# A change to a kernel

A Trainium2 kernel in raw Bass. Each change is traced through the code before it is run; then its result is given, and at the end why.

## The inputs

From the reference program:

~~~python
kernel_name = 'mk_perceiver_d1_seqx_r4_7b1e54'
~~~

The reference program's inputs, by name, type and shape:

~~~text
x: float32 [32, 32, 256]
ctx_1024: float32 [32, 257, 256]
mask_1x1xSxS2_ik1: int32 [1, 1, 32, 257]
L0_xattn_Wq: float32 [256, 256]
L0_xattn_bq: float32 [256]
L0_xattn_Wk: float32 [256, 256]
L0_xattn_bk: float32 [256]
L0_xattn_Wv: float32 [256, 256]
L0_xattn_bv: float32 [256]
L0_xattn_Wo: float32 [256, 256]
L0_xattn_bo: float32 [256]
L0_attn_W_Q: float32 [256, 256]
L0_attn_W_K: float32 [256, 256]
L0_attn_W_V: float32 [256, 256]
L0_attn_W_O: float32 [256, 256]
L0_ffn_router_w: float32 [256, 8]
L0_ffn_w0_kernel: float32 [8, 256, 1368]
L0_ffn_w1_kernel: float32 [8, 256, 1368]
L0_ffn_wo_kernel: float32 [8, 1368, 256]
~~~

## The kernel

This version passes the check below. Parts that the changes do not touch are left out, as marked.

~~~python
from contextlib import ExitStack
import concourse.bass as bass
from concourse import mybir
F32 = mybir.dt.float32
F32R = mybir.dt.float32r
I32 = mybir.dt.int32
ALU = mybir.AluOpType
ACT = mybir.ActivationFunctionType
X = mybir.AxisListType.X
P = 128
B, S, D = 32, 32, 256
SC = 257
NH, DH = 16, 16
KH = D // P
BT = P // S
TT = B // BT
HG = P // S
G = NH // HG
E, CAP = 8, 32
HF = 1368
HT = -(-HF // P)
SL = TT * CAP
# ... lines 23 to 29 stand in the diff
    ident = np.eye(P)
    before = (p[:, None] < p[None, :])
    freq = np.float32(10000.0) ** (np.float32(-2.0) * np.arange(DH // 2, dtype=np.float32) / np.float32(DH))
    angle = (p % S).astype(np.float32)[:, None] * freq
    cos, sin = np.cos(angle), np.sin(angle)
# ... lines 35 to 42 stand in the diff
def build(nc, x, ctx_in, mask, weights, xbq, xbk, xbv, xbo, router, w0, w1, wo, table, out):
    with ExitStack() as stack:
        program(nc, stack, x, ctx_in, mask, weights, xbq, xbk, xbv, xbo, router, w0, w1, wo, table, out)
def program(nc, stack, x, ctx_in, mask, weights, xbq, xbk, xbv, xbo, router, w0, w1, wo, table, out):
    def sb(name, shape, dt=F32, scope=stack):
        return scope.enter_context(nc.sbuf_tensor(name, shape, dt))
    def f(ap):
        return ap.bitcast(F32)
    tab = sb("tab", [P, NC_])
    at = [0]
    def column(n):
        at[0] += n
# ... lines 55 to 61 stand in the diff
    WT_lo = sb("WT_lo", [P, 8, KH, D], F32R)
    x_sb = sb("x_sb", [P, TT, D])
    O_all = sb("O_all", [P, TT, D])
    stat_all = sb("stat_all", [P, TT, NH, 2])
# ... lines 66 to 69 left out
    router_sb = sb("router_sb", [P, KH, E])
    C_all = sb("C_all", [P, TT, E * CAP])
    XT_hi = sb("XT_hi", [P, KH, E, SL], F32R)
    XT_lo = sb("XT_lo", [P, KH, E, SL], F32R)
    early = ExitStack()
    mask_i = sb("mask_i", [P, SC], I32, early)
    mask_add = sb("mask_add", [P, SC], scope=early)
    QT = sb("QT", [P, KH, TT * P], scope=early)
    KLT = sb("KLT", [P, KH, B], scope=early)
    ctx_raw = sb("ctx_raw", [P, 4, KH, D], scope=early)
# ... lines 80 to 92 left out
    ctxT_hi = sb("ctxT_hi", [P, 2, KH, 2 * P], F32R, early)
    ctxT_lo = sb("ctxT_lo", [P, 2, KH, 2 * P], F32R, early)
    KT = sb("KT", [P, 2, KH, SC + 1], scope=early)
    V = sb("V", [P, 4, 2, D], scope=early)
    Qb = sb("Qb", [P, 2, KH, HG, S], scope=early)
    Sc = sb("Sc", [P, 2, G, SC + 1], scope=early)
    Pr = sb("Pr", [P, 2, G, SC + 1], scope=early)
    nmax = sb("nmax", [P, 2, G], scope=early)
    PT = sb("PT", [P, 2, 2, G, P], scope=early)
    rinv = sb("rinv", [P, NH], scope=early)
    Ot = sb("Ot", [P, D], scope=early)
    OT_hi, OT_lo = sb("OT_hi", [P, KH, P], F32R, early), sb("OT_lo", [P, KH, P], F32R, early)
    ln_bn = {w: sb("ln_bn" + w, [P, 6], scope=early) for w in "bc"}
    ln_mv = {w: sb("ln_mv" + w, [P, 2], scope=early) for w in "bc"}
    ln_r = {w: sb("ln_r" + w, [P, 1], scope=early) for w in "bc"}
    y1, y2 = sb("y1", [P, D], scope=early), sb("y2", [P, D], scope=early)
# ... lines 109 to 127 stand in the diff
    RW = 3
    W01_hi, W01_lo = sb("W01_hi", [P, RW, 2, KH, P], F32R), sb("W01_lo", [P, RW, 2, KH, P], F32R)
    act = sb("act", [P, 3, SL])
# ... lines 131 to 137 left out
    bk = [bank[:, i, :] for i in range(8)]
    names = """const_in x_in bias_in last_in router_in mask_in xbo_done
        ones_set maskb_set ln1_stats ln1_var ln1_rstd ln1_done
        first_made first_act first_dve
        ctx_turned ctx_hi ctx_lo k_made v_made k_ready kl_ready v_ready qb_ready s_made s_read
# ... lines 143 to 152 stand in the diff
    w_in = [stack.enter_context(nc.semaphore(f"w_in{i}")) for i in range(8)]
    ctx_in_sem = [stack.enter_context(nc.semaphore(f"ctx_in{i}")) for i in range(4)]
    CH = [(0, 4), (4, 8), (8, HT)]
# ... lines 156 to 167 left out
    slots = [("bias", 0)] + [("w", i) for i in range(8)] + [("xT", c) for c in range(4)] + [("q", c) for c in range(4)]
# ... lines 169 to 181 left out
    def exists(n, count):
        return not isinstance(n, int) or 0 <= n < count
    def beyond(n, least):
        return not isinstance(n, int) or n >= least
    def one(n):
        return slice(n, n + 1) if isinstance(n, int) else bass.ds(n, 1)
    def tile_of(array, t):
        return array[:, one(t), :].rearrange("p a n -> p (a n)")
# ... lines 190 to 200 left out
    def wait_freed(eng, name, e, t, ring):
        if t >= ring:
            eng.wait_ge(sm[name], HT * (e + 1) + t - ring + 1)
        else:
            before_ = max(z for z in range(HT) if z % ring == t % ring)
# ... lines 206 to 212 stand in the diff
        sp.dma_start(tab[:, :], table).then_inc(sm["const_in"], 16)
        for i in range(8):
            sp.dma_start(w_raw[:, i, :, :], weights[i].rearrange("(o p) n -> p o n", p=P)).then_inc(w_in[i], 16)
            if i == 0:
                sp.dma_start(x_sb[:, :, :], x.rearrange("(j b) s d -> (b s) j d", b=BT)).then_inc(sm["x_in"], 16)
        sp.dma_start(last_raw[:, :], ctx_in[:, SC - 1, :]).then_inc(sm["last_in"], 16)
        for h in range(HG):
            sp.dma_start(mask_i[h * S:(h + 1) * S, :], mask[0, 0]).then_inc(sm["mask_in"], 16)
        for i, vec in enumerate((xbq, xbk, xbv)):
            sp.dma_start(bias_raw[KH * i:KH * i + KH, :], vec.rearrange("(k p) -> k p", p=P)).then_inc(sm["bias_in"], 16)
        sp.dma_start(bo_row[:, :], xbo.rearrange("(a n) -> a n", a=1).broadcast_to([P, D])).then_inc(sm["bias_in"], 16)
        sp.dma_start(router_sb[:, :, :], router.rearrange("(k p) e -> p k e", p=P)).then_inc(sm["router_in"], 16)
        def load_ctx(j, first, last):
            for u in range(4):
# ... lines 227 to 229 left out
                src = ctx_in[bass.ds(b, 1), 0:2 * P, :] if not isinstance(b, int) else ctx_in[b:b + 1, 0:2 * P, :]
                sp.dma_start(ctx_raw[:, u, :, :], src.rearrange("a (t p) d -> p (a t) d", p=P)).then_inc(ctx_in_sem[u], 16)
        over_tiles(sp, load_ctx)
        def load_expert(e, first):
            for c, (t0, t1) in enumerate(CH):
# ... lines 235 to 238 left out
                for n, w in enumerate((w0, w1)):
                    src = w[bass.ds(e, 1), :, a:z] if not first else w[e:e + 1, :, a:z]
                    sp.dma_start(raw01[:, n, :, a:z], src.rearrange("a (k p) n -> p (a k) n", p=P)).then_inc(raw_in[c], 16)
                full = z // P * P
                src = wo[bass.ds(e, 1), a:full, :] if not first else wo[e:e + 1, a:full, :]
                sp.dma_start(raw2[:, t0:full // P, :], src.rearrange("a (t p) n -> p (a t) n", p=P)).then_inc(raw_in[c], 16)
                if full < z:
                    src = wo[bass.ds(e, 1), full:z, :] if not first else wo[e:e + 1, full:z, :]
                    sp.dma_start(raw2[0:z - full, HT - 1, :], src.rearrange("a p n -> p (a n)")).then_inc(raw_in[c], 16)
# ... lines 248 to 258 left out
    def _(pe):
# ... lines 260 to 377 left out
        def outputs(b, r):
# ... lines 379 to 382 left out
            made = min(b + 3, B) if isinstance(b, int) else b + 3
            pe.wait_ge(sm["v_ready"], made)
# ... lines 385 to 391 left out
        def turn_cross(t):
# ... lines 393 to 395 left out
            if beyond(t, 1):
                pe.wait_ge(sm["b_scaled"], t)
# ... lines 398 to 409 left out
        def turn_norm(t):
# ... lines 411 to 415 left out
            last.then_inc(sm["b_yT_made"], 1)
        def project_self(t, of_values):
# ... lines 418 to 425 left out
            for n, i in enumerate((6,) if of_values else (4, 5)):
# ... lines 427 to 429 left out
            last.then_inc(sm["b_v_made" if of_values else "b_qk_made"], 1)
        def turn_qk(t):
            if not exists(t, TT):
                return
            pe.wait_ge(sm["b_rope"], t + 1)
            pe.wait_ge(sm["b_v"], t + 1)
# ... lines 436 to 461 stand in the diff
        def self_outputs(t):
            if not exists(t, TT):
                return
            pe.wait_ge(sm["b_pT_act"], t + 1)
# ... lines 466 to 473 stand in the diff
                return
            pe.wait_ge(sm["b_o"], t + 1)
            for k in range(KH):
                last = pe.transpose(bk[6][:, k * P:(k + 1) * P], O2[:, k * P:(k + 1) * P], ident)
# ... lines 478 to 487 left out
        def turn_router(t):
            if not exists(t, TT):
                return
            pe.wait_ge(sm["c_y"], t + 1)
            for k in range(KH):
                last = pe.transpose(bk[6][:, k * P:(k + 1) * P], y2[:, k * P:(k + 1) * P], ident)
            last.then_inc(sm["c_yT_made"], 1)
        def logits(t):
            if not exists(t, TT):
                return
            pe.wait_ge(sm["c_yT"], t + 1)
# ... lines 499 to 518 stand in the diff
        turn_ctx(1, 1, 16)
        def step(j):
            for u in range(4):
                b = 4 * j + u
                energies(b, u, 0)
                outputs(b - 2, (u - 2) % 4)
                if u == 0:
# ... lines 526 to 537 stand in the diff
                energies(b, u, 1)
# ... lines 539 to 560 stand in the diff
                last = pe.transpose(bk[i][:, q * P:(q + 1) * P], C_all[:, t, k * P:(k + 1) * P], ident)
            last.then_inc(sm["ct_made"], 1)
        pe.wait_ge(sm["ct_read"], 4)
        def up(e, t):
# ... lines 565 to 568 left out
            for i in range(2):
                for k in range(KH):
                    last = product3(pe, bk[3 * i + t % 3][0:w, 0:SL], W01_hi[:, t % RW, i, k, 0:w],
                                    W01_lo[:, t % RW, i, k, 0:w], XT_hi[:, k, one(e), :], XT_lo[:, k, one(e), :],
# ... lines 573 to 587 left out
        pe.sem_inc(sm["h_made"], HT)
        pe.sem_inc(sm["y_made"], HT)
# ... lines 590 to 597 left out
        pe.wait_ge(sm["y_read"], E + 1)
        pe.wait_ge(sm["y_read_act"], E + 1)
# ... lines 600 to 604 left out
    def _(ac):
        for n, (kind, i) in enumerate(slots):
            src = bk[n % 8]
# ... lines 608 to 626 left out
        def split_ctx(b, r):
# ... lines 628 to 632 left out
            ac.activation(ctxT_hi[:, r % 2, :, :], halves(bk[0]), ACT.Copy).then_inc(sm["ctx_hi"], 1)
        def keep_keys(b, r):
# ... lines 635 to 639 left out
            for t in range(KH):
                last = ac.activation(KT[:, r % 2, t, 0:2 * P], bk[1][:, t * D:(t + 1) * D], ACT.Identity,
                                     bias=bk_col[:, t:t + 1])
# ... lines 643 to 651 left out
        def exps(b, r, gs):
            if not exists(b, B):
                return
            for g in gs:
                ac.wait_ge(sm["s_read"], 4 * b + g + 1)
                if g == 0 and beyond(b, 2):
                    ac.wait_ge(sm["pt_made"], 2 * b - 2)
                    ac.wait_ge(sm["stats_moved"], b - 1)
                ac.activation(Pr[:, r % 2, g, 0:SC], Sc[:, r % 2, g, 0:SC], ACT.Exp, bias=nmax[:, r % 2, g:g + 1],
                              scale=-1.0, accum_out=Pr[:, r % 2, g, SC:SC + 1]).then_inc(sm["p_ready"], 1)
        def keep_probs(b, r):
# ... lines 663 to 665 left out
            if beyond(b, 2):
                ac.wait_ge(sm["o_made"], b - 1)
            ac.activation(PT[:, r % 2, 0, :, :], bk[5].rearrange("p (g n) -> p g n", g=G), ACT.Copy)\
              .then_inc(sm["pt0_ready"], 1)
        def keep(t, made, dst, src, ready):
# ... lines 671 to 676 stand in the diff
                return
            ac.wait_ge(sm["a_oT_made"], t + 1)
            for k in range(KH):
                last = ac.activation(OT_hi[:, k, :], bk[2][:, k * P:(k + 1) * P], ACT.Identity, bias=bv_col[:, k:k + 1])
            last.then_inc(sm["a_oT_hi"], 1)
        def self_exp(t):
            if not exists(t, TT):
                return
            ac.wait_ge(sm["b_shift"], t + 1)
            if beyond(t, 1):
                ac.wait_ge(sm["b_pT_made"], t)
            ac.activation(pr2[:, :, :, :, :], sc2[:, :, :, :, :], ACT.Exp).then_inc(sm["b_exp"], 1)
        def spread_probs(t):
            if not exists(t, TT):
                return
            ac.wait_ge(sm["diag_zero"], 1)
            ac.wait_ge(sm["b_pT_made"], t + 1)
            if beyond(t, 1):
                ac.wait_ge(sm["b_o_made"], t)
            for b in range(2):
# ... lines 697 to 715 stand in the diff
        split_ctx(1, 1)
        def step(j):
            for u in range(4):
# ... lines 719 to 725 stand in the diff
                    spread_probs(j - 2)
                elif u == 3:
                    keep(j - 1, "b_yT_made", yT_hi[:, :, :], halves(bk[2][:, 0:D]), "b_yT_hi")
                    keep(j - 2, "b_oT_made", O2T_hi[:, :, :], halves(bk[6][:, 0:D]), "b_oT_hi")
                split_ctx(b + 2, u)
# ... lines 731 to 747 stand in the diff
                ac.activation(CT[:, 2 * (i + q):2 * (i + q) + 2, :, :],
                              bk[i + q].rearrange("p (t k n) -> p t k n", t=2, k=2), ACT.Copy).then_inc(sm["ct_read"], 1)
        ac.sem_inc(sm["split_act"], HT)
        ac.sem_inc(sm["gelu_done"], HT)
        ac.sem_inc(sm["hhi_done"], HT)
        ac.sem_inc(sm["y_read_act"], 1)
        with ac.Fori(0, 2) as half_:
            for q in range(4):
                e = 4 * half_ + q
                for t in range(HT + 1):
                    if t < HT:
# ... lines 759 to 761 left out
                        ac.activation(W01_hi[:, t % RW, :, :, 0:w].rearrange("p i k n -> p (i k) n"),
                                      raw01[:, :, :, t * P:t * P + w].rearrange("p i k n -> p (i k) n"), ACT.Copy)\
                          .then_inc(sm["split_act"], 1)
                    if t >= 1:
# ... lines 766 to 773 left out
                        ac.activation(hid_hi[0:w, tt % 3, :], hid[0:w, tt % 3, :], ACT.Copy).then_inc(sm["hhi_done"], 1)
# ... lines 775 to 780 left out
    def _(ve):
# ... lines 782 to 784 left out
        ve.tensor_scalar(mask_add[:, :], mask_i[:, :], 0.0, MASKED * 4.0, ALU.is_equal, ALU.mult).then_inc(sm["maskb_set"], 1)
# ... lines 786 to 792 left out
        ve.tensor_scalar(mv[:, :, 1], mv[:, :, 1], EPS, None, ALU.add).then_inc(sm["ln1_var"], 1)
# ... lines 794 to 798 left out
        for n, (kind, i) in enumerate(slots):
# ... lines 800 to 802 left out
            src = bk[n % 8]
# ... lines 804 to 807 left out
            if kind == "lastT":
                hi, lo = (z[:, :, :, :].rearrange("p k b s -> p (k b) s") for z in (lastT_hi, lastT_lo))
                src = src[:, 0:KH * B].unsqueeze(2).broadcast_to([P, KH * B, S])
            else:
                src = src.rearrange("p (k n) -> p k n", k=KH)
            ve.tensor_tensor(lo, src, f(hi), ALU.subtract).then_inc(sm["first_dve"], 1)
# ... lines 814 to 821 left out
        def maxima(b, r, pair):
# ... lines 823 to 825 left out
            for q in range(2):
# ... lines 827 to 829 left out
                ve.sem_inc(sm["turns_ve"], 1)
                ve.tensor_tensor_reduce(Sc[:, r % 2, g, 0:SC], bk[3 + q][:, 0:SC], mask_add[:, :], -0.25, 3e38,
                                        ALU.add, ALU.min, nmax[:, r % 2, g:g + 1]).then_inc(sm["s_read"], 1)
# ... lines 833 to 835 left out
        def keep_outputs(b, r):
# ... lines 837 to 840 left out
            for h in range(HG):
                src = bk[7][h * S:(h + 1) * S, 0:D].rearrange("p (g h d) -> p g h d", g=G, h=HG)[:, :, h, :]
# ... lines 843 to 858 left out
        def invert_sums(t):
            if not exists(t, TT):
                return
            ve.wait_ge(sm["stats_moved"], BT * t + BT)
            if beyond(t, 1):
                ve.wait_ge(sm["a_norm"], t)
            ve.sem_inc(sm["turns_ve"], 1)
            ve.reciprocal(rinv[:, :], stat_all[:, one(t), :, 1].rearrange("p a h -> p (a h)")).then_inc(sm["a_inv"], 1)
        def split_cross(t):
# ... lines 868 to 870 left out
            for k in range(KH):
                last = ve.scalar_tensor_tensor(out=OT_lo[:, k, :], in0=bk[2][:, k * P:(k + 1) * P], scalar=bv_col[:, k:k + 1],
                                               in1=f(OT_hi[:, k, :]), op0=ALU.add, op1=ALU.subtract)
            last.then_inc(sm["a_oT_lo"], 1)
        def add_and_norm(t, made, src, who, dst):
            if not exists(t, TT):
                return
            ve.wait_ge(sm[made], t + 1)
            added = ("a_x1", "b_x2")[who == "c"]
            ve.tensor_tensor(tile_of(x_sb, t), src, tile_of(x_sb, t), ALU.add).then_inc(sm[added], 1)
            ve.wait_ge(sm[added], t + 1)
            if beyond(t, 1):
                ve.wait_ge(sm[who + "_y"], t)
            ve.sem_inc(sm["turns_ve"], 1)
            ve.bn_stats(ln_bn[who][:, :], tile_of(x_sb, t)).then_inc(sm[who + "_bn"], 1)
            ve.wait_ge(sm[who + "_bn"], t + 1)
            ve.sem_inc(sm["turns_ve"], 1)
            ve.bn_aggr(ln_mv[who][:, :], ln_bn[who][:, :]).then_inc(sm[who + "_mv"], 1)
            ve.wait_ge(sm[who + "_mv"], t + 1)
# ... lines 890 to 896 stand in the diff
            if not exists(t, TT):
                return
            ve.wait_ge(sm[hi_done], t + 1)
            ve.tensor_tensor(lo, src, f(hi), ALU.subtract).then_inc(sm[ready], 1)
        def rotate(t):
# ... lines 902 to 904 left out
            if beyond(t, 1):
                ve.wait_ge(sm["b_qkT_made"], t)
            pq = bk[2].rearrange("p (h d) -> p h d", d=DH)
            turned = qk[:, :].rearrange("p (h d) -> p h d", d=DH)
            ve.tensor_tensor(turned, pq, cos16.unsqueeze(1).broadcast_to([P, 2 * NH, DH]), ALU.mult).then_inc(sm["b_cos"], 1)
            ve.tensor_tensor(qk_s[:, :, 0::2], pq[:, :, 1::2], nsin8.unsqueeze(1).broadcast_to([P, 2 * NH, DH // 2]),
                             ALU.mult)
            ve.tensor_tensor(qk_s[:, :, 1::2], pq[:, :, 0::2], sin8.unsqueeze(1).broadcast_to([P, 2 * NH, DH // 2]),
                             ALU.mult).then_inc(sm["b_sin"], 1)
        def spread_queries(t):
            if not exists(t, TT):
                return
            ve.wait_ge(sm["b_kT"], t + 1)
            if beyond(t, 1):
                ve.wait_ge(sm["b_s_made"], t)
            ve.tensor_tensor(qTb[:, :, :, :, :].rearrange("p k b h s -> p (k b) h s"),
                             bk[2][:, 0:D].rearrange("p (kb s) -> p kb s", s=S).unsqueeze(2).broadcast_to([P, KH * BT, HG, S]),
                             block.unsqueeze(1).unsqueeze(3).broadcast_to([P, KH * BT, HG, S]), ALU.mult)\
              .then_inc(sm["b_qT"], 1)
        flat = lambda t: t[:, :, :, :, :].rearrange("p a g b s -> p (a g b) s")
        def shift_scores(t):
            if not exists(t, TT):
                return
# ... lines 928 to 936 stand in the diff
            ve.tensor_tensor(flat(sc2), flat(sc2), mx2[:, :].unsqueeze(2).broadcast_to([P, NH, S]), ALU.subtract)\
              .then_inc(sm["b_shift"], 1)
# ... lines 939 to 951 stand in the diff
            ve.wait_ge(sm["diag_zero"], 1)
            ve.wait_ge(sm["b_pT_made"], t + 1)
            if beyond(t, 1):
                ve.wait_ge(sm["b_o_made"], t)
            for b in range(2, BT):
# ... lines 957 to 1015 stand in the diff
        def step(j):
            for u in range(4):
                b = 4 * j + u
                maxima(b, u, 0)
# ... lines 1020 to 1026 stand in the diff
                elif u == 3:
                    low_parts(j - 1, "b_yT_hi", yT_lo[:, :, :], halves(bk[2][:, 0:D]), yT_hi[:, :, :], "b_yT_lo")
                    low_parts(j - 2, "b_oT_hi", O2T_lo[:, :, :], halves(bk[6][:, 0:D]), O2T_hi[:, :, :], "b_oT_lo")
                split_ctx(b + 2, u)
# ... lines 1031 to 1049 stand in the diff
        ve.sem_inc(sm["hlo_done"], HT)
        ve.sem_inc(sm["y_read"], 1)
        with ve.Fori(0, 2) as half_:
            for q in range(4):
                e = 4 * half_ + q
                for t in range(HT + 1):
                    if t < HT:
# ... lines 1057 to 1060 left out
                        ve.tensor_tensor(W01_lo[:, t % RW, :, :, 0:w].rearrange("p i k n -> p (i k) n"),
                                         raw01[:, :, :, t * P:t * P + w].rearrange("p i k n -> p (i k) n"),
                                         f(W01_hi[:, t % RW, :, :, 0:w]).rearrange("p i k n -> p (i k) n"), ALU.subtract)\
# ... lines 1064 to 1077 left out
                for g in range(4):
                    dst = Y[q * CAP:(q + 1) * CAP, 4 + g, one(half_), :].rearrange("p a n -> p (a n)")
                    last = ve.tensor_copy(dst, bk[7][g * CAP:(g + 1) * CAP, 0:D])
                last.then_inc(sm["y_read"], 1)
        for j in range(TT):
# ... lines 1083 to 1085 left out
            ve.tensor_tensor(fin[:, j % 4, :], bk[j][:, 0:D], x_sb[:, j, :], ALU.add).then_inc(sm["fin_done"], 1)
    @block_.gpsimd
    def _(po):
        po.wait_ge(sm["ones_set"], 1)
        po.wait_ge(sm["ln1_var"], 1)
        po.tensor_tensor(rstd[:, :], mv[:, :, 1], half[:, :], ALU.pow).then_inc(sm["ln1_rstd"], 1)
        po.wait_ge(sm["const_in"], 16)
        po.wait_ge(sm["bias_in"], 64)
        po.wait_ge(sm["ln1_done"], TT)
        for j in range(TT):
# ... lines 1096 to 1102 stand in the diff
            if beyond(b, 2):
                po.wait_ge(sm["s_made"], 2 * b - 2)
            for_b = slice(b * S, (b + 1) * S) if isinstance(b, int) else bass.ds(b * S, S)
            po.tensor_tensor(Qb[:, r % 2, :, :, :], QT[:, :, for_b].unsqueeze(2).broadcast_to([P, KH, HG, S]),
                             block.unsqueeze(1).unsqueeze(3).broadcast_to([P, KH, HG, S]), ALU.mult)\
              .then_inc(sm["qb_ready"], 1)
            po.tensor_copy(KT[:, r % 2, :, 2 * P:SC], KLT[:, :, one(b)]).then_inc(sm["kl_ready"], 1)
        def by_head(ap):
            return ap.rearrange("p (h d) -> p h d", d=DH)
        def finish_cross(t):
            if not exists(t, TT):
                return
            if beyond(t, 1):
                po.wait_ge(sm["a_oT_made"], t)
            po.wait_ge(sm["a_inv"], t + 1)
            prob = stat_all[:, one(t), :, 0].rearrange("p a h -> p (a h)")
            po.tensor_tensor(by_head(Ot[:, :]), by_head(tile_of(VL_all, t)), prob.unsqueeze(2).broadcast_to([P, NH, DH]),
                             ALU.mult).then_inc(sm["a_last"], 1)
            po.wait_ge(sm["o_read"], BT * t + BT)
            po.wait_ge(sm["a_last"], t + 1)
            po.tensor_tensor(Ot[:, :], Ot[:, :], tile_of(O_all, t), ALU.add).then_inc(sm["a_add"], 1)
            po.wait_ge(sm["a_add"], t + 1)
            po.tensor_tensor(by_head(Ot[:, :]), by_head(Ot[:, :]), rinv[:, :].unsqueeze(2).broadcast_to([P, NH, DH]),
                             ALU.mult).then_inc(sm["a_norm"], 1)
        def rotate(t):
            if not exists(t, TT):
                return
            po.wait_ge(sm["b_cos"], t + 1)
            po.wait_ge(sm["b_sin"], t + 1)
            po.tensor_tensor(qk[:, :], qk[:, :], qk_s[:, :, :].rearrange("p h d -> p (h d)"), ALU.add).then_inc(sm["b_rope"], 1)
        def power(t, who):
            if not exists(t, TT):
# ... lines 1135 to 1140 stand in the diff
            for u in range(4):
                spread(4 * j + u + 1, (u + 1) % 4)
                if u == 1:
                    finish_cross(j - 1)
                elif u == 2:
                    power(j - 1, "b")
# ... lines 1147 to 1153 stand in the diff
            for q in range(4):
                e = 4 * half_ + q
                for t in range(HT):
                    w = width(t)
                    split_ready(po, e, t)
                    wait_freed(po, "y_made", e, t, RW)
                    po.sem_inc(sm["turns_po"], 1)
                    po.tensor_copy(W2_hi[0:w, t % RW, :], raw2[0:w, t, :]).then_inc(sm["hi2"], 1)
                    po.wait_ge(sm["hi2"], HT * e + t + 1)
                    po.tensor_tensor(W2_lo[0:w, t % RW, :], raw2[0:w, t, :], f(W2_hi[0:w, t % RW, :]), ALU.subtract)\
# ... lines 1164 to 1185 left out
~~~

## The check

Each version is built for the chip and then run in the instruction-level simulator with its race detector on. The run must end, and the outputs must be finite and agree with the reference within bounds. A version can fail by a data race, a semaphore race, a deadlock, NaN or inf, wrong values, a read of memory that it has not written, or a refusal by the build. The simulator fills memory that was never written with NaN and refuses most reads of bytes that still belong to an earlier tile. The race detector takes semaphore waits and drains, with what follows from them, as order. Queue order serves between TensorE's matmuls and transposes, except in the row-tile case below; on another engine it does not order a compute instruction's write after an earlier compute instruction's read, whatever the distance. It also counts as data races, when nothing orders them, two engines on one PSUM bank and 32-partition quadrant, reads included; two matmuls from different row tiles of one tiling mode into one bank and quadrant; and two Pool instructions in which different Q7 cores both read or both write the same 16 partitions, the cores being counted from each operand's start partition. A wait on an engine's compute instruction covers its earlier compute instructions. Most reads of SBUF or PSUM bytes last written under another tensor's name are refused, padding included.

## Change 1, to the kernel above

~~~diff
--- before.py
+++ after.py
@@ -23,7 +23,7 @@
 SP_ = SL // P
 EPS = 1e-5
 MASKED = -1e20
-NC_ = 128 + 128 + 16 + 8 + 8 + 32 + 4 + 8 + 32
+NC_ = 128 + 128 + 16 + 8 + 8 + 32 + 4 + 8 + 8 + 256
 def constants():
     import numpy as np
     p = np.arange(P)
@@ -35,8 +35,9 @@
     causal = np.where(np.arange(S)[None, :] <= (p % S)[:, None], 0.0, -1e30)
     block = (p % 64)[:, None] // DH == np.arange(HG)
     expert = np.broadcast_to(np.arange(E) - E, (P, E))
-    slot = np.broadcast_to(np.arange(CAP), (P, CAP))
-    parts = [ident, before, np.repeat(cos, 2, 1), sin, -sin, causal, block, expert, slot]
+    first_slot = np.broadcast_to(CAP * np.arange(E), (P, E))
+    slot = np.broadcast_to(np.arange(E * CAP), (P, E * CAP))
+    parts = [ident, before, np.repeat(cos, 2, 1), sin, -sin, causal, block, expert, first_slot, slot]
     table = np.concatenate([np.asarray(t, np.float32) for t in parts], 1)
     assert table.shape == (P, NC_)
     return table
@@ -55,7 +56,7 @@
         return tab[:, at[0] - n:at[0]]
     ident, before = column(P), column(P)
     cos16, sin8, nsin8 = column(DH), column(DH // 2), column(DH // 2)
-    causal, block, expert_no, slot_no = column(S), column(HG), column(E), column(CAP)
+    causal, block, expert_no, first_slot, slot_no = column(S), column(HG), column(E), column(E), column(E * CAP)
     ones = sb("ones", [P, P])
     half = sb("half", [P, TT])
     WT_hi = sb("WT_hi", [P, 8, KH, D], F32R)
@@ -109,19 +110,27 @@
     yT_hi, yT_lo = sb("yT_hi", [P, KH, P], F32R, early), sb("yT_lo", [P, KH, P], F32R, early)
     qk_s = sb("qk_s", [P, 2 * NH, DH], scope=early)
     qk = sb("qk", [P, 2 * D], scope=early)
-    Vs = sb("Vs", [P, D], scope=early)
+    Vs = sb("Vs", [P, NH, DH + 1], scope=early)
     kT = sb("kT", [P, KH, P], scope=early)
     qTb = sb("qTb", [P, KH, BT, HG, S], scope=early)
     sc2 = sb("sc2", [P, 2, 2, BT, S], scope=early)
     pr2 = sb("pr2", [P, 2, 2, BT, S], scope=early)
-    mx2, sum2, inv2 = (sb(n, [P, NH], scope=early) for n in ("mx2", "sum2", "inv2"))
+    mx2, inv2 = (sb(n, [P, NH], scope=early) for n in ("mx2", "inv2"))
     PTd = sb("PTd", [P, G, HG, BT, S], scope=early)
     O2 = sb("O2", [P, D], scope=early)
     O2T_hi, O2T_lo = sb("O2T_hi", [P, KH, P], F32R, early), sb("O2T_lo", [P, KH, P], F32R, early)
     yTf = sb("yTf", [P, KH, P], scope=early)
-    rt = sb("rt", [P, 16, E], scope=early)
-    eq1, eq2 = sb("eq1", [P, E, CAP], scope=early), sb("eq2", [P, E, CAP], scope=early)
-    disp = sb("disp", [P, E * CAP], scope=early)
+    lg, gates, eq_, pick, rest = (sb(n, [P, TT, E], scope=early) for n in ("lg", "gates", "eq", "pick", "rest"))
+    chosen = sb("chosen", [P, 2, TT, E], scope=early)
+    weighted = sb("weighted", [P, TT, E], scope=early)
+    counted = sb("counted", [P, TT, E], scope=early)
+    pos = sb("pos", [P, 2, TT, E], scope=early)
+    over = sb("over", [P, 2, TT, E], scope=early)
+    rmax, rsum, rinv_, lowest = (sb(n, [P, TT], scope=early) for n in ("rmax", "rsum", "rinv_", "lowest"))
+    gate = sb("gate", [P, 2, TT], scope=early)
+    slot_of = sb("slot_of", [P, 2, TT], scope=early)
+    second = sb("second", [P, 2, E * CAP], scope=early)
+    disp = sb("disp", [P, 2, E * CAP], scope=early)
     early.close()
     raw01 = sb("raw01", [P, 2, KH, HF])
     raw2 = sb("raw2", [P, HT, D])
@@ -143,10 +152,10 @@
         p_ready sums_ready pt_made pt0_ready pt1_ready o_made o_read stats_moved
         a_inv a_last a_add a_norm a_oT_made a_oT_hi a_oT_lo a_wo_made a_x1
         b_bn b_mv b_var b_r b_y b_yT_made b_yT_hi b_yT_lo b_qk_made b_v_made b_cos b_sin b_rope b_v
-        b_qkT_made b_kT b_qT b_s0_made b_s_made b_scaled b_max b_shift b_exp b_sum b_inv b_p b_pT_made b_pT_act b_pT_dve b_o_made b_o
+        b_qkT_made b_kT b_qT b_s_made b_scaled b_max b_shift b_exp b_inv b_pT_made b_pT_act b_pT_dve b_o_made b_o
         b_oT_made b_oT_hi b_oT_lo b_wo_made b_x2
-        c_bn c_mv c_var c_r c_y c_yT_made c_yT c_logits_made c_dve c_exp c_m12 c_pos_made c_c c_disp
-        c_x_made c_x_hi c_x_lo diag_zero
+        c_bn c_mv c_var c_r c_y c_yT_made c_yT c_logits_made c_lg c_kept r_dve r_exp r_chosen r_pos_made r_slots r_first r_both r_disp
+        r_x_made r_x_hi r_x_lo diag_zero
         split_act split_dve split_pool h_made gelu_done h_done hhi_done hlo_done y_made y_read
         y_read_act ct_made ct_read comb_made fin_done out_done hi2 turns_ve turns_po""".split()
     sm = {n: stack.enter_context(nc.semaphore(n)) for n in names}
@@ -206,7 +215,6 @@
             eng.wait_ge(sm[name], HT * e + before_ + 1)
     def done(e, t):
         return HT * (e + 1) + t + 1
-    NCD = 23
     block_ = stack.enter_context(nc.Block())
     @block_.sync
     def _(sp):
@@ -436,26 +444,24 @@
             for i in range(4):
                 last = pe.transpose(bk[2][:, i * P:(i + 1) * P], qk[:, i * P:(i + 1) * P], ident)
             last.then_inc(sm["b_qkT_made"], 1)
-        def scores(t, gp):
-            if not exists(t, TT):
-                return
-            if gp == 0:
-                pe.wait_ge(sm["b_kT"], t + 1)
-                pe.wait_ge(sm["b_qT"], t + 1)
-            else:
-                pe.wait_ge(sm["b_s0_made"], t + 1)
+        def scores(t):
+            if not exists(t, TT):
+                return
+            pe.wait_ge(sm["b_kT"], t + 1)
+            pe.wait_ge(sm["b_qT"], t + 1)
+            if beyond(t, 1):
+                pe.wait_ge(sm["c_lg"], t)
             for gh in range(2):
                 for b in range(BT):
-                    at_ = ((gp * 2 + gh) * BT + b) * S
-                    last = pe.matmul(bk[2][:, at_:at_ + S], qTb[64 * gp:64 * gp + 64, gh, b, :, :],
-                                     kT[64 * gp:64 * gp + 64, gh, b * S:(b + 1) * S], start=True, stop=True)
-            last.then_inc(sm[("b_s0_made", "b_s_made")[gp]], 1)
+                    for gp in range(2):
+                        at_ = (gh * BT + b) * S
+                        last = pe.matmul(bk[2 + 4 * gp][:, at_:at_ + S], qTb[64 * gp:64 * gp + 64, gh, b, :, :],
+                                         kT[64 * gp:64 * gp + 64, gh, b * S:(b + 1) * S], start=True, stop=True)
+            last.then_inc(sm["b_s_made"], 1)
         def turn_self_probs(t):
             if not exists(t, TT):
                 return
-            pe.wait_ge(sm["b_p"], t + 1)
-            if beyond(t, 1):
-                pe.wait_ge(sm["c_x_lo"], t)
+            pe.wait_ge(sm["b_exp"], t + 1)
             for g in range(G):
                 last = pe.transpose(bk[6][:, g * P:(g + 1) * P], pr2[:, g % 2, g // 2, :, :], ident)
             last.then_inc(sm["b_pT_made"], 1)
@@ -466,8 +472,8 @@
             pe.wait_ge(sm["b_pT_dve"], t + 1)
             for g in range(G):
                 for h in range(HG):
-                    c = (g * HG + h) * DH
-                    last = pe.matmul(bk[6][:, c:c + DH], PTd[:, g, h, :, :], Vs[:, c:c + DH], start=True, stop=True)
+                    c = (g * HG + h) * (DH + 1)
+                    last = pe.matmul(bk[6][:, c:c + DH + 1], PTd[:, g, h, :, :], Vs[:, g * HG + h, :], start=True, stop=True)
             last.then_inc(sm["b_o_made"], 1)
         def turn_self(t):
             if not exists(t, TT):
@@ -499,20 +505,6 @@
             for k in range(KH):
                 last = pe.matmul(bk[6][:, 0:E], yTf[:, k, :], router_sb[:, k, :], start=k == 0, stop=k == KH - 1)
             last.then_inc(sm["c_logits_made"], 1)
-        def positions(t):
-            if not exists(t, TT):
-                return
-            pe.wait_ge(sm["c_m12"], t + 1)
-            pe.matmul(bk[6][:, 0:2 * E], before, rt[:, 10:12, :], start=True, stop=True)
-            pe.matmul(bk[6][:, 2 * E:3 * E], ones[:, :], rt[:, 10, :], start=True, stop=True)\
-              .then_inc(sm["c_pos_made"], 1)
-        def dispatch(t):
-            if not exists(t, TT):
-                return
-            pe.wait_ge(sm["c_disp"], t + 1)
-            for m in range(KH):
-                last = pe.matmul(bk[6][:, m * D:(m + 1) * D], y2[:, m * P:(m + 1) * P], disp[:, :], start=True, stop=True)
-            last.then_inc(sm["c_x_made"], 1)
         turn_ctx(0, 0, 16)
         keys(0, 0)
         values(0, 0)
@@ -526,12 +518,11 @@
                     project_self(j - 2, True)
                     turn_router(j - 3)
                 elif u == 1:
-                    scores(j - 2, 0)
-                    positions(j - 3)
+                    scores(j - 2)
                 elif u == 2:
                     turn_cross(j - 1)
                     turn_self_probs(j - 2)
-                else:
+                elif u == 3:
                     turn_norm(j - 1)
                     turn_self(j - 2)
                 turn_ctx(b + 2, (u + 2) % 4, 16 * (j + 1 + (u + 2) // 4))
@@ -539,22 +530,29 @@
                 if u == 0:
                     turn_qk(j - 2)
                     logits(j - 3)
-                elif u == 1:
-                    scores(j - 2, 1)
                 elif u == 2:
                     project_cross(j - 1)
                     self_outputs(j - 2)
-                else:
+                elif u == 3:
                     project_self(j - 1, False)
                     project_out(j - 2)
                 keys(b + 1, (u + 1) % 4)
                 turn_probs(b - 1, (u - 1) % 4, 0)
-                if u == 1:
-                    dispatch(j - 3)
                 values(b + 1, (u + 1) % 4)
                 turn_probs(b - 1, (u - 1) % 4, 1)
         pipeline(step)(pe)
-        pe.wait_ge(sm["c_x_lo"], TT)
+        pe.wait_ge(sm["r_chosen"], 1)
+        pe.matmul(bk[0][:, 0:2 * TT * E], before, chosen[:, :, :, :], start=True, stop=True)
+        pe.matmul(bk[0][:, 2 * TT * E:3 * TT * E], ones[:, :], chosen[:, 0, :, :], start=True, stop=True)\
+          .then_inc(sm["r_pos_made"], 1)
+        pe.wait_ge(sm["c_kept"], TT)
+        for t in range(TT):
+            pe.wait_ge(sm["r_disp"], t + 1)
+            for m in range(KH):
+                last = pe.matmul(bk[(t + 1) % 8][:, m * D:(m + 1) * D], O_all[:, t, m * P:(m + 1) * P], disp[:, t % 2, :],
+                                 start=True, stop=True)
+            last.then_inc(sm["r_x_made"], 1)
+        pe.wait_ge(sm["r_x_lo"], TT)
         for i in range(4):
             for q in range(4):
                 t, k = 2 * i + q // 2, q % 2
@@ -671,6 +669,8 @@
             if not exists(t, TT):
                 return
             ac.wait_ge(sm[made], t + 1)
+            if made == "b_v_made" and beyond(t, 1):
+                ac.wait_ge(sm["b_o_made"], t)
             ac.activation(dst, src, ACT.Copy).then_inc(sm[ready], 1)
         def split_cross(t):
             if not exists(t, TT):
@@ -697,19 +697,6 @@
                 last = ac.activation(PTd[b * S:(b + 1) * S, :, :, b, :].rearrange("p g h s -> p (g h) s"),
                                      bk[6][b * S:(b + 1) * S, :].rearrange("p (gh s) -> p gh s", s=S), ACT.Copy)
             last.then_inc(sm["b_pT_act"], 1)
-        def router_exp(t):
-            if not exists(t, TT):
-                return
-            ac.wait_ge(sm["c_dve"], NCD * t + 1)
-            ac.activation(rt[:, 1, :], bk[6][:, 0:E], ACT.Exp, bias=rt[:, 0, 0:1], accum_out=rt[:, 0, 1:2])\
-              .then_inc(sm["c_exp"], 1)
-        def keep_inputs(t):
-            if not exists(t, TT):
-                return
-            ac.wait_ge(sm["c_x_made"], t + 1)
-            cols = slice(t * CAP, (t + 1) * CAP) if isinstance(t, int) else bass.ds(t * CAP, CAP)
-            ac.activation(XT_hi[:, :, :, cols], bk[6].rearrange("p (k e c) -> p k e c", k=KH, e=E), ACT.Copy)\
-              .then_inc(sm["c_x_hi"], 1)
         split_ctx(0, 0)
         keep_keys(0, 0)
         keep_values(0, 0)
@@ -719,7 +706,8 @@
                 b = 4 * j + u
                 exps(b, u, (0, 1))
                 if u == 0:
-                    keep(j - 2, "b_v_made", Vs[:, :], bk[2][:, 0:D], "b_v")
+                    keep(j - 2, "b_v_made", Vs[:, :, 0:DH],
+                         bk[2][:, 0:D].rearrange("p (h d) -> p h d", d=DH), "b_v")
                     keep(j - 3, "c_yT_made", yTf[:, :, :], halves(bk[6][:, 0:D]), "c_yT")
                 elif u == 2:
                     split_cross(j - 1)
@@ -731,17 +719,20 @@
                 exps(b, u, (2, 3))
                 if u == 0:
                     keep(j - 2, "b_qkT_made", kT[:, :, :], halves(bk[2][:, D:2 * D]), "b_kT")
-                    router_exp(j - 3)
+                    if exists(j - 3, TT):
+                        keep(j - 3, "c_logits_made", tile_of(lg, j - 3), bk[6][:, 0:E], "c_lg")
                 elif u == 1:
                     self_exp(j - 2)
-                elif u == 2:
-                    keep(j - 2, "b_o_made", O2[:, :], bk[6][:, 0:D], "b_o")
                 keep_keys(b + 1, (u + 1) % 4)
                 keep_probs(b - 1, (u - 1) % 4)
-                if u == 1:
-                    keep_inputs(j - 3)
                 keep_values(b + 1, (u + 1) % 4)
         pipeline(step)(ac)
+        ac.wait_ge(sm["r_dve"], 2)
+        ac.activation(eq_[:, :, :], rest[:, :, :], ACT.Exp).then_inc(sm["r_exp"], 1)
+        for t in range(TT):
+            ac.wait_ge(sm["r_x_made"], t + 1)
+            ac.activation(XT_hi[:, :, :, t * CAP:(t + 1) * CAP],
+                          bk[(t + 1) % 8].rearrange("p (k e c) -> p k e c", k=KH, e=E), ACT.Copy).then_inc(sm["r_x_hi"], 1)
         for i in range(0, 4, 2):
             ac.wait_ge(sm["ct_made"], i + 2)
             for q in range(2):
@@ -890,7 +881,7 @@
             ve.tensor_scalar(ln_mv[who][:, 1:2], ln_mv[who][:, 1:2], EPS, None, ALU.add).then_inc(sm[who + "_var"], 1)
             ve.wait_ge(sm[who + "_r"], t + 1)
             if beyond(t, 1):
-                ve.wait_ge(sm["b_yT_made" if who == "b" else "c_x_made"], t)
+                ve.wait_ge(sm["b_yT_made" if who == "b" else "c_kept"], t)
             ve.tensor_scalar(dst, tile_of(x_sb, t), ln_mv[who][:, 0:1], ln_r[who][:, 0:1], ALU.subtract, ALU.mult)\
               .then_inc(sm[who + "_y"], 1)
         def low_parts(t, hi_done, lo, src, hi, ready):
@@ -928,9 +919,12 @@
             ve.wait_ge(sm["b_s_made"], t + 1)
             if beyond(t, 1):
                 ve.wait_ge(sm["b_exp"], t)
-            ve.scalar_tensor_tensor(out=flat(sc2), in0=bk[2].rearrange("p (q s) -> p q s", s=S), scalar=0.25,
-                                    in1=causal.unsqueeze(1).broadcast_to([P, NH, S]), op0=ALU.mult, op1=ALU.add)\
-              .then_inc(sm["b_scaled"], 1)
+            for gp in range(2):
+                last = ve.scalar_tensor_tensor(
+                    out=sc2[:, gp, :, :, :].rearrange("p g b s -> p (g b) s"),
+                    in0=bk[2 + 4 * gp][:, 0:2 * BT * S].rearrange("p (q s) -> p q s", s=S), scalar=0.25,
+                    in1=causal.unsqueeze(1).broadcast_to([P, 2 * BT, S]), op0=ALU.mult, op1=ALU.add)
+            last.then_inc(sm["b_scaled"], 1)
             ve.wait_ge(sm["b_scaled"], t + 1)
             ve.tensor_reduce(mx2[:, :], flat(sc2), X, ALU.max).then_inc(sm["b_max"], 1)
             ve.wait_ge(sm["b_max"], t + 1)
@@ -939,13 +933,12 @@
         def normalise(t):
             if not exists(t, TT):
                 return
-            ve.wait_ge(sm["b_exp"], t + 1)
-            ve.tensor_reduce(sum2[:, :], flat(pr2), X, ALU.add).then_inc(sm["b_sum"], 1)
-            ve.wait_ge(sm["b_sum"], t + 1)
-            ve.reciprocal(inv2[:, :], sum2[:, :]).then_inc(sm["b_inv"], 1)
+            ve.wait_ge(sm["b_o_made"], t + 1)
+            sums = bk[6][:, 0:NH * (DH + 1)].rearrange("p (h d) -> p h d", d=DH + 1)
+            ve.reciprocal(inv2[:, :], sums[:, :, DH]).then_inc(sm["b_inv"], 1)
             ve.wait_ge(sm["b_inv"], t + 1)
-            ve.tensor_tensor(flat(pr2), flat(pr2), inv2[:, :].unsqueeze(2).broadcast_to([P, NH, S]), ALU.mult)\
-              .then_inc(sm["b_p"], 1)
+            ve.tensor_tensor(O2[:, :].rearrange("p (h d) -> p h d", d=DH), sums[:, :, 0:DH],
+                             inv2[:, :].unsqueeze(2).broadcast_to([P, NH, DH]), ALU.mult).then_inc(sm["b_o"], 1)
         def spread_probs(t):
             if not exists(t, TT):
                 return
@@ -957,59 +950,6 @@
                 last = ve.tensor_copy(PTd[b * S:(b + 1) * S, :, :, b, :].rearrange("p g h s -> p (g h) s"),
                                       bk[6][b * S:(b + 1) * S, :].rearrange("p (gh s) -> p gh s", s=S))
             last.then_inc(sm["b_pT_dve"], 1)
-        count = [0]
-        def chain(t, ins):
-            ins.then_inc(sm["c_dve"], 1)
-            count[0] += 1
-            ve.wait_ge(sm["c_dve"], NCD * t + count[0])
-        def choose(t):
-            if not exists(t, TT):
-                return
-            count[0] = 0
-            ve.wait_ge(sm["c_logits_made"], t + 1)
-            chain(t, ve.tensor_reduce(rt[:, 0, 0:1], bk[6][:, 0:E], X, ALU.max, negate=True))
-            ve.wait_ge(sm["c_exp"], t + 1)
-            chain(t, ve.reciprocal(rt[:, 0, 2:3], rt[:, 0, 1:2]))
-            chain(t, ve.tensor_scalar(rt[:, 2, :], rt[:, 1, :], rt[:, 0, 2:3], None, ALU.mult))
-            for k, (src, one_hot, gate) in enumerate(((2, 10, 3), (7, 11, 4))):
-                chain(t, ve.tensor_reduce(rt[:, 0, gate:gate + 1], rt[:, src, :], X, ALU.max))
-                chain(t, ve.tensor_scalar(rt[:, 5, :], rt[:, src, :], rt[:, 0, gate:gate + 1], None, ALU.is_equal))
-                chain(t, ve.tensor_tensor(rt[:, 6, :], rt[:, 5, :], expert_no, ALU.mult))
-                chain(t, ve.tensor_reduce(rt[:, 0, 5:6], rt[:, 6, :], X, ALU.min))
-                chain(t, ve.tensor_scalar(rt[:, one_hot, :], expert_no, rt[:, 0, 5:6], None, ALU.is_equal))
-                if k == 0:
-                    chain(t, ve.tensor_scalar(rt[:, 8, :], rt[:, 10, :], -1.0, 1.0, ALU.mult, ALU.add))
-                    chain(t, ve.tensor_tensor(rt[:, 7, :], rt[:, 2, :], rt[:, 8, :], ALU.mult))
-            chain(t, ve.tensor_scalar(rt[:, 12, :], rt[:, 10, :], rt[:, 0, 3:4], None, ALU.mult))
-            ve.tensor_scalar(rt[:, 13, :], rt[:, 11, :], rt[:, 0, 4:5], None, ALU.mult).then_inc(sm["c_m12"], 1)
-            ve.wait_ge(sm["c_m12"], t + 1)
-        def combine_weights(t):
-            if not exists(t, TT):
-                return
-            ve.wait_ge(sm["c_pos_made"], t + 1)
-            chain(t, ve.tensor_scalar(rt[:, 14, :], bk[6][:, 2 * E:3 * E], float(CAP), None, ALU.min))
-            chain(t, ve.tensor_tensor(rt[:, 15, :], bk[6][:, E:2 * E], rt[:, 14, :], ALU.add))
-            slot_b = slot_no.unsqueeze(1).broadcast_to([P, E, CAP])
-            wide = lambda a: a.unsqueeze(2).broadcast_to([P, E, CAP])
-            chain(t, ve.tensor_tensor(eq1[:, :, :], slot_b, wide(bk[6][:, 0:E]), ALU.is_equal))
-            chain(t, ve.tensor_tensor(eq1[:, :, :], eq1[:, :, :], wide(rt[:, 12, :]), ALU.mult))
-            chain(t, ve.tensor_tensor(eq2[:, :, :], slot_b, wide(rt[:, 15, :]), ALU.is_equal))
-            chain(t, ve.tensor_tensor(eq2[:, :, :], eq2[:, :, :], wide(rt[:, 13, :]), ALU.mult))
-            chain(t, ve.tensor_tensor(tile_of(C_all, t), eq1[:, :, :].rearrange("p e c -> p (e c)"),
-                                      eq2[:, :, :].rearrange("p e c -> p (e c)"), ALU.add))
-            assert count[0] == NCD, count[0]
-            if beyond(t, 1):
-                ve.wait_ge(sm["c_x_made"], t)
-            ve.tensor_scalar(disp[:, :], tile_of(C_all, t), 0.0, None, ALU.not_equal).then_inc(sm["c_disp"], 1)
-        def keep_inputs(t):
-            if not exists(t, TT):
-                return
-            ve.wait_ge(sm["c_x_hi"], t + 1)
-            cols = slice(t * CAP, (t + 1) * CAP) if isinstance(t, int) else bass.ds(t * CAP, CAP)
-            for k in range(KH):
-                last = ve.tensor_tensor(XT_lo[:, k, :, cols], bk[6][:, k * D:(k + 1) * D].rearrange("p (e c) -> p e c", e=E),
-                                        f(XT_hi[:, k, :, cols]), ALU.subtract)
-            last.then_inc(sm["c_x_lo"], 1)
         split_ctx(0, 0)
         split_ctx(1, 1)
         ve.wait_ge(sm["maskb_set"], 1)
@@ -1020,7 +960,6 @@
                 keep_outputs(b - 2, (u - 2) % 4)
                 if u == 1:
                     invert_sums(j - 1)
-                    combine_weights(j - 3)
                 elif u == 2:
                     split_cross(j - 1)
                     spread_probs(j - 2)
@@ -1031,19 +970,73 @@
                 maxima(b, u, 1)
                 if u == 0:
                     spread_queries(j - 2)
-                    choose(j - 3)
                 elif u == 1:
                     shift_scores(j - 2)
-                    keep_inputs(j - 3)
                 elif u == 2:
+                    normalise(j - 2)
                     add_and_norm(j - 1, "a_wo_made", bk[2][:, 0:D], "b", y1[:, :])
-                else:
+                elif u == 3:
                     rotate(j - 1)
                     add_and_norm(j - 2, "b_wo_made", bk[6][:, 0:D], "c", y2[:, :])
                 keep_probs(b - 1, (u - 1) % 4)
-                if u == 1:
-                    normalise(j - 2)
         pipeline(step)(ve)
+        count = [0]
+        def chain(ins):
+            ins.then_inc(sm["r_dve"], 1)
+            count[0] += 1
+            ve.wait_ge(sm["r_dve"], count[0])
+        per_expert = lambda a: a.unsqueeze(2).broadcast_to([P, TT, E])
+        per_tile = lambda a: a.unsqueeze(1).broadcast_to([P, TT, E])
+        ve.wait_ge(sm["c_lg"], TT)
+        chain(ve.tensor_reduce(rmax[:, :], lg[:, :, :], X, ALU.max))
+        chain(ve.tensor_tensor(rest[:, :, :], lg[:, :, :], per_expert(rmax[:, :]), ALU.subtract))
+        ve.wait_ge(sm["r_exp"], 1)
+        chain(ve.tensor_reduce(rsum[:, :], eq_[:, :, :], X, ALU.add))
+        chain(ve.reciprocal(rinv_[:, :], rsum[:, :]))
+        chain(ve.tensor_tensor(gates[:, :, :], eq_[:, :, :], per_expert(rinv_[:, :]), ALU.mult))
+        for k, src in enumerate((gates, rest)):
+            chain(ve.tensor_reduce(gate[:, k, :], src[:, :, :], X, ALU.max))
+            chain(ve.tensor_tensor(eq_[:, :, :], src[:, :, :], per_expert(gate[:, k, :]), ALU.is_equal))
+            chain(ve.tensor_tensor(pick[:, :, :], eq_[:, :, :], per_tile(expert_no), ALU.mult))
+            chain(ve.tensor_reduce(lowest[:, :], pick[:, :, :], X, ALU.min))
+            chain(ve.tensor_tensor(chosen[:, k, :, :], per_tile(expert_no), per_expert(lowest[:, :]), ALU.is_equal))
+            if k == 0:
+                chain(ve.tensor_tensor(weighted[:, :, :], chosen[:, 0, :, :], gates[:, :, :], ALU.mult))
+                chain(ve.tensor_tensor(rest[:, :, :], gates[:, :, :], weighted[:, :, :], ALU.subtract))
+        ve.sem_inc(sm["r_chosen"], 1)
+        ve.wait_ge(sm["r_pos_made"], 1)
+        n = TT * E
+        bank_pos = bk[0][:, 0:3 * n].rearrange("p (w t e) -> p w t e", w=3, t=TT)
+        chain(ve.tensor_scalar(counted[:, :, :], bank_pos[:, 2], float(CAP), None, ALU.min))
+        ve.tensor_copy(pos[:, 0, :, :], bank_pos[:, 0])
+        chain(ve.tensor_tensor(pos[:, 1, :, :], bank_pos[:, 1], counted[:, :, :], ALU.add))
+        chain(ve.tensor_scalar(over[:, :, :, :], pos[:, :, :, :], float(CAP), 1e4, ALU.is_ge, ALU.mult))
+        chain(ve.tensor_tensor(over[:, :, :, :], over[:, :, :, :], pos[:, :, :, :], ALU.add))
+        flat2 = lambda a: a[:, :, :, :].rearrange("p w t e -> p (w t) e")
+        chain(ve.tensor_tensor(flat2(over), flat2(over), first_slot.unsqueeze(1).broadcast_to([P, 2 * TT, E]), ALU.add))
+        chain(ve.tensor_tensor(over[:, :, :, :], over[:, :, :, :], chosen[:, :, :, :], ALU.mult))
+        chain(ve.tensor_reduce(slot_of[:, :, :].rearrange("p w t -> p (w t)"), flat2(over), X, ALU.add))
+        for t in range(TT + 3):
+            if t < TT:
+                ve.tensor_scalar(C_all[:, t, :], slot_no, slot_of[:, 0, t:t + 1], gate[:, 0, t:t + 1], ALU.is_equal, ALU.mult)
+                if t >= 2:
+                    ve.wait_ge(sm["r_both"], t - 1)
+                ve.tensor_scalar(second[:, t % 2, :], slot_no, slot_of[:, 1, t:t + 1], gate[:, 1, t:t + 1],
+                                 ALU.is_equal, ALU.mult).then_inc(sm["r_first"], 1)
+            if 1 <= t < TT + 1:
+                ve.wait_ge(sm["r_both"], t)
+                if t >= 3:
+                    ve.wait_ge(sm["r_x_made"], t - 2)
+                ve.tensor_scalar(disp[:, (t - 1) % 2, :], C_all[:, t - 1, :], 0.0, None, ALU.not_equal)\
+                  .then_inc(sm["r_disp"], 1)
+            if t >= 3:
+                i = t - 3
+                ve.wait_ge(sm["r_x_hi"], i + 1)
+                for k in range(KH):
+                    last = ve.tensor_tensor(XT_lo[:, k, :, i * CAP:(i + 1) * CAP],
+                                            bk[(i + 1) % 8][:, k * D:(k + 1) * D].rearrange("p (e c) -> p e c", e=E),
+                                            f(XT_hi[:, k, :, i * CAP:(i + 1) * CAP]), ALU.subtract)
+                last.then_inc(sm["r_x_lo"], 1)
         ve.wait_ge(sm["ct_read"], 4)
         ve.sem_inc(sm["split_dve"], HT)
         ve.sem_inc(sm["h_done"], HT)
@@ -1096,7 +1089,8 @@
             po.tensor_tensor(x_sb[:, j, :], x_sb[:, j, :], bo_row[:, :], ALU.add).then_inc(sm["xbo_done"], 1)
         po.wait_ge(sm["first_act"], NS)
         po.wait_ge(sm["first_dve"], sum(by_dve))
-        po.memset(PTd[:, :, :, :, :], 0.0).then_inc(sm["diag_zero"], 1)
+        po.memset(PTd[:, :, :, :, :], 0.0)
+        po.memset(Vs[:, :, DH:DH + 1], 1.0).then_inc(sm["diag_zero"], 1)
         def spread(b, r):
             if not exists(b, B):
                 return
@@ -1135,6 +1129,12 @@
                 return
             po.wait_ge(sm[who + "_var"], t + 1)
             po.tensor_tensor(ln_r[who][:, :], ln_mv[who][:, 1:2], half[:, 0:1], ALU.pow).then_inc(sm[who + "_r"], 1)
+        def keep_normed(t):
+            if not exists(t, TT):
+                return
+            po.wait_ge(sm["c_y"], t + 1)
+            po.sem_inc(sm["turns_po"], 1)
+            po.tensor_copy(tile_of(O_all, t), y2[:, :]).then_inc(sm["c_kept"], 1)
         spread(0, 0)
         po.wait_ge(sm["xbo_done"], TT)
         def step(j):
@@ -1147,7 +1147,11 @@
                 elif u == 3:
                     rotate(j - 1)
                     power(j - 2, "c")
+                    keep_normed(j - 2)
         pipeline(step)(po)
+        for t in range(TT):
+            po.wait_ge(sm["r_first"], t + 1)
+            po.tensor_tensor(C_all[:, t, :], C_all[:, t, :], second[:, t % 2, :], ALU.add).then_inc(sm["r_both"], 1)
         po.wait_ge(sm["ct_made"], 4)
         po.sem_inc(sm["split_pool"], HT)
         with po.Fori(0, 2) as half_:
~~~

### Trace

1. The hunks, in order.
 - Table: `NC_` grows, with `first_slot` of 8 and `slot` of 256 columns.
 - Buffers: `Vs` becomes [P,16,17]; `sum2`, `rt`, `eq1`, `eq2` go; `lg`, `gates`, `eq_`, `pick`, `rest`, `chosen`, `pos`, `over`, `second`, `disp` [P,2,256] and others come.
 - Semaphores: `b_s0_made`, `b_sum`, `b_p` and the old `c_*` routing names go; `c_lg`, `c_kept`, `r_*` come.
 - PE: `scores` in one pass over banks 2 and 6; `turn_self_probs` waits `b_exp`; 17-column outputs; routing matmuls after the pipeline.
 - Scalar: a new wait in `keep`, a logits copy, an Exp and `XT_hi` copies in the tail.
 - Vector: split scaling, `normalise` after the matmul, batched routing.
 - Pool: `Vs` ones, `keep_normed`, the `C_all` sum.

2. Table. 128+128+16+8+8+32+4+8+8+256 = 596, and the parts have these widths in this order, which the `column` calls follow.

3. Space. Printed early buffers up to `yTf` come to about 100112 B per partition. The router group is 5·256+512+512+512+512+128+64+64+2048+2048 = 7680, giving 107792. Printed permanent ones: `tab` 2384, `ones` 512, `half` 32, `WT` 32768, `x_sb` 8192, `O_all` 8192, `stat_all` 1024, `router_sb` 64, `C_all` 8192, `XT` 32768: 94128. Sum 201920, against about 208 KiB. `VL_all` (8192 if it is [P,TT,D]) and the small buffers are declared in omitted lines, so about 2.8 KB would remain for them. The total cannot be closed; a build refusal stays possible.

4. `scores`, row tiles. K is 64; gp=0 writes `bk[2]`, gp=1 writes `bk[6]`, columns (gh·4+b)·32, at most 256. Do two row tiles meet in one bank? `bk[2 + 4 * gp]` separates them.

5. Bank 6 before `scores`. At t=0 (j=2) no `c_lg` wait exists; the startup readers precede the `b_kT` (Scalar) and `b_qT` (Vector) instructions, so those waits cover them. At t=5, bank 6 last held `logits(4)`; `c_lg >= 5` means tile 4 is copied. At t=7, `c_lg >= 7` covers tile 6. Bank 2 afterwards: `turn_cross(j-1)` waits `b_scaled >= j-1`, which is tile j-2. Bank 6 afterwards: `b_exp` follows `b_shift`, which follows both scaling reads. The dropped `c_x_lo` wait guarded a dispatch that now comes after the pipeline.

6. Scaling. Each half reads 256 columns as [8,32] into `sc2[:, gp]`; (gh,b) order agrees with `at_`. Only the last instruction increments, and a wait on it covers the first. One PSUM operand each. `pr2` now has only PE as reader, guarded by `b_pT_made >= t`.

7. `Vs`. Is the ones column written before PE reads it? `po.memset(Vs[:, :, DH:DH + 1], 1.0).then_inc(sm["diag_zero"], 1)`; both `spread_probs` wait `diag_zero`, and PE waits `b_pT_act` and `b_pT_dve`. The memset covers PTd's too, being later on Pool. The values go to columns 0:16, disjoint bytes. Overwriting tile t-1's values waits `b_o_made >= t`.

8. Outputs. c = 17·head, last 255+17 = 272 ≤ 512. Each `start=True` clears bits and not data, so earlier pieces survive. `normalise` takes the reciprocal of column 16, waits `b_inv`, then multiplies from PSUM by SBUF `inv2`. `O2` of t-1 was read by `turn_self(t-1)`, earlier on PE than the awaited `b_o_made >= t+1`. The old `inv2` read is closed too: `turn_self(t-1)` waited `b_o`. Bank 6 is then rewritten by `turn_self`, after `b_o`.

9. `y2`. The old guard `c_x_made` implied that PE had finished its transposes. Does `c_kept` alone leave `turn_router(t-1)` unordered with the next `y2` write? The Pool copy says nothing about PE. However, `add_and_norm(j-2)` first waits `b_wo_made >= t+1`, from `project_out(j-2)` at u=3, after `turn_router(j-3)` at u=0 in PE order. MATMULs complete in program order, as the Trainium skill's TensorE page states, so the transposes are covered.

10. `keep_normed` overwrites `O_all` tile t on Pool, where `finish_cross(t)` read it. Queue order would not serve; `po.wait_ge(sm["a_add"], t + 1)` already waited for that read's completion. Vector's writes were ordered by `o_read`. Progress: `power(j-2, "c")` comes before the wait on `c_y`, and the spreads needed for step j's remaining energies have been issued.

11. Logits. `keep` copies `bk[6][:, 0:8]` into `lg`, under an `exists` guard. For t=0..7 `c_lg` reaches 8, which Vector awaits. No left-out reader of `lg` matters, the tensor being new.

12. Routing chain. Counts: rmax 1, `rest` 2, so Scalar's `r_dve >= 2` means `rest` is complete. Vector waits `r_exp` before reading `eq_`. Every later link waits its own count, so in-place reuse of `eq_`, `rest` and `over` is ordered. `r_chosen` is a bare `sem_inc`, but the preceding link waited for completion. Only one engine increments each of these semaphores.

13. Positions. Two matmuls write columns 0:128 and 128:192 of bank 0. `r_chosen` follows both Scalar's and Vector's pipeline reads. The `tensor_copy` into `pos[:, 0]` has no increment; the following link's wait covers it. An overflow adds 1e4, so no value 0..255 matches. Otherwise slot = 32e + position, as in the old two-way comparison. Ties still choose the lowest expert, through the minimum of e−8.

14. Dispatch loop. t=0: `C_all[0]` and `second[0]` are written, `r_first`=1. t=1: `second[1]`; `r_both>=1`, then `disp[0]`. t=2: `second[0]` reused after `r_both>=1`; `disp[1]`. t=3: `r_both>=2`, `disp[0]` reused after `r_x_made>=1`, then tile 0's low part after `r_x_hi>=1`. t=8: `disp[1]` for tile 7 after `r_both>=8` and `r_x_made>=6`. t=9, 10 finish tiles 6 and 7. Pool and PE each need only earlier increments, so no cycle forms.

15. Dispatch banks 1..7, then 0, each used once; bank 0's position reads precede `r_disp`=8. Scalar reads a bank before `r_x_hi`, Vector after it. PE's `C_all` transposes wait `r_x_lo >= 8`, which implies `r_both` = 8 and all copies.

16. Reused space. `raw01` and `raw2` take the first 33152 B of the early region; the routing buffers lie past 100000 B. The conditions on those loads are left out, as is part of the later layout.

17. Weighing. No printed line gives a race, deadlock or wrong value. The riskiest new access is the `y2` rewrite, closed by the `b_wo_made` wait in `add_and_norm`. Remaining doubt is the SBUF total. The forecast is a pass.

Verdict before the run: it passes the check (chance of passing: 77 in 100).

### Result

The version passed the check.

## Why change 1 passed

A near version deadlocked:

~~~text
DeadlockException: Deadlock detected!
simulate(): machine quiescent with 8 timeline(s) still parked — deadlock:
  Core 0: ACT waits for PE, PE waits for ACT.
  The program has branches, so an instruction said to be still to come may never run.
  Core 0: ACT is stuck at I-3894 (EventSemaphore, just before kernel.py:639): k_made (Sem119) is 6 and must be >= 7. PE I-791 (Matmult, kernel.py:171) would add 1, but comes 25 instructions after I-764, where PE is stuck; 13 more instructions would add to it.
[cut]
~~~

From that version to this one:

~~~diff
--- before.py
+++ after.py
@@ -523,5 +523,5 @@
                     turn_cross(j - 1)
                     turn_self_probs(j - 2)
-                else:
+                elif u == 3:
                     turn_norm(j - 1)
                     turn_self(j - 2)
@@ -534,5 +534,5 @@
                     project_cross(j - 1)
                     self_outputs(j - 2)
-                else:
+                elif u == 3:
                     project_self(j - 1, False)
                     project_out(j - 2)
@@ -976,5 +976,5 @@
                     normalise(j - 2)
                     add_and_norm(j - 1, "a_wo_made", bk[2][:, 0:D], "b", y1[:, :])
-                else:
+                elif u == 3:
                     rotate(j - 1)
                     add_and_norm(j - 2, "b_wo_made", bk[6][:, 0:D], "c", y2[:, :])
~~~

The rule comes from the code: once the `u == 1` branch with `scores(j - 2, 1)` is removed, a plain `else:` would also run at u = 1. In this version the TensorE step says `elif u == 3:` before `project_self(j - 1, False)` and `project_out(j - 2)`, so both follow `turn_norm(j - 1)` and `turn_self(j - 2)` of that same u = 3.

The near version kept `else:` there. At j = 1, u = 1 (b = 5), `project_self(0, False)` is then issued before `keys(6)`. Its input for tile 0 starts with `turn_norm(0)`, which TensorE issues only at u = 3 and Scalar copies by `keep(j - 1, "b_yT_made", ...)`.

The message agrees: `k_made (Sem119) is 6 and must be >= 7`. Six increments are keys 0 to 5; the seventh is `keys(6)`, whose `PE I-791` comes after `I-764`, where PE is stuck. Scalar, parked just before line 639, likely inside `keep_keys`, cannot reach the u = 3 `keep`: `ACT waits for PE, PE waits for ACT`. The wait at I-764 is likely `b_yT_hi`; the waits of `project_self` are left out and the message does not name it.

On a chip this is not run.

The trace in hindsight. The forecast was right. Step 17's chosen risk, the `y2` rewrite, does close by `b_wo_made`. Recounted and correct: 596 columns, 107792 + 94128 = 201920 bytes, 272 output columns, and the tail loop's counts.

The place where the near version broke was not examined: step 1 does not list the change from `else:` to `elif u == 3:` after the `u == 1` branch was removed, and no step asks which calls of TensorE's second chain run at u = 1 (steps 4 and 5 follow only `scores(j - 2)` there). Step 9 takes `project_out` to run at u = 3 only, which that line guarantees.

Steps 3 and 16 rested on left-out declarations and loads. The pass shows that the buffers of step 3 fit in this build; it does not give their total.

To carry over. When a change removes a middle branch from an if/elif chain in an unrolled step, list which values now reach a trailing `else:`, and check that calls made earlier do not wait on work that the same queue issues later.
